# A change to a kernel

A Trainium2 kernel in raw Bass. Each change is traced through the code before it is run; then its result is given, and at the end why.

## The inputs

The reference program's inputs, by name, type and shape:

~~~text
x: float32 [50000, 128]
src: int32 [50000]
dst: int32 [50000]
edge_attr_70: float32 [50000, 70]
edge_weight: float32 [50000]
L0_gnn_W_self0: float32 [128, 128]
L0_gnn_W_neigh0: float32 [128, 128]
L0_gnn_b0: float32 [128]
L0_gnn_W_self1: float32 [128, 128]
L0_gnn_W_neigh1: float32 [128, 128]
L0_gnn_b1: float32 [128]
L1_gnn_Wf: float32 [449, 128]
L1_gnn_bf: float32 [128]
L1_gnn_Wq: float32 [128, 128]
L1_gnn_Wk: float32 [128, 128]
L1_gnn_Wa: float32 [128, 1]
L1_gnn_Wu: float32 [128, 128]
L1_gnn_bu: float32 [128]
L2_gnn_W: float32 [128, 128]
L2_gnn_b: float32 [128]
L2_gnn_bn_gamma: float32 [128]
L2_gnn_bn_beta: float32 [128]
L2_gnn_ln_gamma: float32 [128]
L2_gnn_ln_beta: float32 [128]
L3_gnn_W: float32 [3, 128, 128]
L3_gnn_b: float32 [3, 128]
~~~

## The kernel

This version passes the check below. Parts that the changes do not touch are left out, as marked.

~~~python
from contextlib import ExitStack
import concourse.bass as bass
from concourse import mybir
F32 = mybir.dt.float32
BF16 = mybir.dt.bfloat16
F16 = mybir.dt.float16
I32 = mybir.dt.int32
ALU = mybir.AluOpType
ACT = mybir.ActivationFunctionType
AX = mybir.AxisListType
P = 128
N_REAL = 50000
D = 128
TILES = 392
NP = TILES * P
STEPS = 2 * TILES
# ... lines 17 to 24 stand in the diff
EF = 65
ZW = 130
EPS = 1e-5
WARM = 16
CHUNKS = [(c * P, min(P, TILES - c * P)) for c in range((TILES + P - 1) // P)]
class Signal:
    def __init__(self, handle, base=WARM):
        self.sem, self.base = handle, base
    def at(self, n):
        return n + self.base
    def advance(self, n):
        self.base += n
class Chain:
    def __init__(self, signal, eng, rounds=0, per_round=0):
        self.counter, self.eng, self.start, self.n = signal, eng, rounds * per_round, 0
    def mark(self, ins):
        ins.then_inc(self.counter.sem, 1)
        self.n += 1
        return self.counter.at(self.start + self.n)
    def wait(self, value=None):
        self.eng.wait_ge(self.counter.sem, self.counter.at(self.start + self.n) if value is None else value)
class Signals:
    def __init__(self, make):
        self.all = []
        def sig(name):
            self.all.append(make(name))
# ... lines 51 to 56 stand in the diff
        self.in_t = sig("in_t")
        self.in_copied = sig("in_copied")
        self.mm_done = sig("mm_done")
        self.mm_read = sig("mm_read")
        self.mm2_done = sig("mm2_done")
        self.out_ready = sig("out_ready")
        self.x_ready = sig("x_ready")
        self.h_ready = sig("h_ready")
# ... lines 65 to 84 left out
def setup(k, ctx):
    nc = k.nc
    def sb(name, shape, dt=F32):
        return ctx.enter_context(nc.sbuf_tensor(name, shape, dt))
    def sig(name, base=WARM):
        return Signal(ctx.enter_context(nc.semaphore(name)), base)
    def dram(name, shape, dt=F32):
        return nc.dram_tensor(name, shape, dt, kind="Internal").ap()
    k.ps = ctx.enter_context(nc.psum_tensor("ps", [P, 8, 512], F32))
    k.ident = sb("ident", [P, P])
    k.iota = sb("iota", [P, P])
    k.w = {n: sb("w_" + n, [P, P]) for n in
           ("self0", "neigh0", "self1", "neigh1", "ni", "nj", "ea", "q", "k", "u", "gcn", "g0", "g1", "g2")}
    k.wf_diff = sb("wf_diff", [P, P])
    k.wa = sb("w_a", [P, 1])
    k.bf = sb("b_f", [P, 1])
    k.b = {n: sb("b_" + n, [P, GT, D]) for n in
# ... lines 102 to 123 stand in the diff
    k.rec = {"dst": dram("rec_dst", [NP, 4]), "src": dram("rec_src", [NP, 2])}
# ... lines 125 to 130 stand in the diff
    k.s = Signals(sig)
    k.norm_signals = [[sig(f"{name}{n}") for n in range(2)] for name in
                      ("bn_ready", "stat_ready", "root_ready", "inverse_ready", "factors_ready")]
    return k
def constants_and_loads(k, ins):
    nc, s = k.nc, k.s
    wf = ins["L1_gnn_Wf"]
    loads = [(k.w["self0"][:, :], ins["L0_gnn_W_self0"]), (k.w["neigh0"][:, :], ins["L0_gnn_W_neigh0"]),
# ... lines 139 to 143 left out
             (k.w["g0"][:, :], ins["L3_gnn_W"][0]), (k.w["g1"][:, :], ins["L3_gnn_W"][1]),
             (k.w["g2"][:, :], ins["L3_gnn_W"][2]), (k.wa[:, :], ins["L1_gnn_Wa"]),
             (k.bf[:, :], ins["L1_gnn_bf"].rearrange("(d a) -> d a", a=1)),
             (k.bn_rows[:, 0, :], ins["L2_gnn_bn_gamma"].rearrange("(a d) -> a d", a=1)),
             (k.bn_rows[:, 1, :], ins["L2_gnn_bn_beta"].rearrange("(a d) -> a d", a=1))]
    biases = {"b0": ins["L0_gnn_b0"], "b1": ins["L0_gnn_b1"], "u": ins["L1_gnn_bu"], "gcn": ins["L2_gnn_b"],
              "ln_g": ins["L2_gnn_ln_gamma"], "ln_b": ins["L2_gnn_ln_beta"],
# ... lines 151 to 156 stand in the diff
        made = ctx.enter_context(nc.semaphore("consts_made"))
# ... lines 158 to 169 stand in the diff
            pool.iota(diff_i[:, :], pattern=[[1, P]], base=0, channel_multiplier=-1).then_inc(made, 1)
            for n in range(8):
                pool.dma_start(k.z[n * P:(n + 1) * P, 0:D], ins["x"][0:P, :]).then_inc(k.pool_dma[n].sem, 16)
                k.pool_dma[n].base = 16
            for n in range(8):
                pool.wait_ge(k.pool_dma[n].sem, 16)
            both = [signal for pair in k.norm_signals for signal in pair]
            for signal in k.s.all + both + [k.dve_chain]:
                pool.sem_inc(signal.sem, WARM)
        @block.vector
        def _(dve):
            dve.wait_ge(made, 2)
            dve.tensor_copy(k.iota[:, :], lane_i[:, :])
# ... lines 183 to 189 stand in the diff
            dve.tensor_tensor(k.w["ni"][:, :], k.w["ni"][:, :], k.wf_diff[:, :], ALU.add)
            dve.tensor_tensor(k.w["nj"][:, :], k.w["nj"][:, :], k.wf_diff[:, :], ALU.subtract)
def prepare(k, ins):
    with ExitStack() as ctx:
        starts = {o: ctx.enter_context(k.nc.sbuf_tensor("starts_" + o, [P, TILES + 1], F32))
                  for o in ("src", "dst")}
        order_edges(k, ins, starts)
        for n, o in enumerate(("src", "dst")):
            plan_steps(k, n, o, starts[o])
def order_edges(k, ins, starts):
    nc, s = k.nc, k.s
    keys = ("src", "dst")
    with ExitStack() as ctx:
        def sb(name, shape, dt=F32):
            return ctx.enter_context(nc.sbuf_tensor(name, shape, dt))
        def sem(name):
            return ctx.enter_context(nc.semaphore(name))
# ... lines 207 to 220 left out
        before = sb("before", [P, P], BF16)
# ... lines 222 to 224 left out
        onehot = sb("onehot_tile", [P, 2, 2, TILES], BF16)
        lane_hot = sb("lane_hot", [P, 2, 4, P], BF16)
        products = sb("products", [P, 2, GT, TILES], BF16)
        rec = {"dst": sb("recs_dst", [P, TILES, 4]), "src": sb("recs_src", [P, TILES, 2])}
# ... lines 229 to 233 left out
        staged = {"dst": sb("staged_dst", [P, 2, GT, 4]), "src": sb("staged_src", [P, 2, GT, 2])}
        iotas, loaded, prepared = sem("iotas"), sem("loaded"), sem("prepared")
        above_ready, counted, starts_read = sem("above_ready"), sem("counted"), sem("starts_read")
# ... lines 237 to 239 left out
        with nc.Block() as block:
            @block.sync
            def _(sp):
                sp.dma_start(k.edge_src[:, :], ins["src"].rearrange("(p t) -> p t", p=P)).then_inc(loaded, 16)
                sp.dma_start(k.edge_dst[:, :], ins["dst"].rearrange("(p t) -> p t", p=P)).then_inc(loaded, 16)
                sp.dma_start(ew[:, :], ins["edge_weight"].rearrange("(p t) -> p t", p=P)).then_inc(loaded, 16)
                sp.wait_ge(loaded, 48)
            @block.gpsimd
            def _(pool):
                pool.iota(bins_i[:, :], pattern=[[1, TILES + 1]], base=0, channel_multiplier=0).then_inc(iotas, 1)
                pool.iota(tri_i[:, :], pattern=[[1, P]], base=0, channel_multiplier=-1).then_inc(iotas, 1)
                pool.iota(edge_i[:, :], pattern=[[1, TILES]], base=0, channel_multiplier=TILES).then_inc(iotas, 1)
            @block.vector
            def _(dve):
# ... lines 254 to 260 left out
                dve.tensor_copy(rec["src"][:, :, 1], edge_i[:, :])
# ... lines 262 to 265 left out
                dve.tensor_scalar(lane_i[:, :], node_i["dst"][:, :], 127, None, ALU.bitwise_and)
                dve.tensor_copy(rec["src"][:, :, 0], node_i["src"][:, :])
                dve.tensor_copy(rec["dst"][:, :, 0], node_i["dst"][:, :])
                dve.tensor_copy(rec["dst"][:, :, 1], node_i["src"][:, :])
                c.mark(dve.tensor_copy(rec["dst"][:, :, 2], ew[:, :]))
                c.mark(dve.tensor_copy(part_b[:, :], ew[:, :]))
                c.wait()
# ... lines 273 to 276 left out
                c.wait()
                c.mark(dve.tensor_tensor(rest[0][:, :], ew[:, :], ew_part[0][:, :], ALU.subtract))
                c.wait()
                c.mark(dve.tensor_copy(part_b[:, :], rest[0][:, :]))
                c.wait()
                c.mark(dve.tensor_copy(ew_part[1][:, :], part_b[:, :]))
                c.wait()
                c.mark(dve.tensor_tensor(rest[1][:, :], rest[0][:, :], ew_part[1][:, :], ALU.subtract))
                c.wait()
                c.mark(dve.tensor_copy(part_b[:, :], rest[1][:, :]))
                c.wait()
                ins_ = c.mark(dve.tensor_copy(ew_part[2][:, :], part_b[:, :]))
                c.wait()
                dve.sem_inc(prepared, 1)
                k.dve_chain.advance(c.n)
        with nc.Block() as block:
            @block.vector
            def _(dve):
                with dve.Fori(0, TILES // 2) as it:
                    for n in range(4):
                        o, t = keys[n % 2], it * 2 + n // 2
                        dve.wait_ge(s.step_done.sem, s.step_done.at(it * 4 + n - 3))
                        dve.tensor_scalar(above[:, n, :], bins[:, :], tile_f[o][:, bass.ds(t, 1)], None,
                                          ALU.is_gt).then_inc(s.onehot_ready.sem, 1)
                for n, o in enumerate(keys):
                    dve.wait_ge(s.step_done.sem, s.step_done.at(2 * TILES))
                    dve.tensor_copy(starts[o][:, :], count_ps[o])
            @block.tensor
            def _(pe):
                def count(it, n, first):
                    pe.wait_ge(s.onehot_ready.sem, s.onehot_ready.at(it * 4 + n + 1))
                    pe.matmul(count_ps[keys[n % 2]], ones[:, :], above[:, n, :], start=first, stop=True,
                              skip_group_check=True).then_inc(s.step_done.sem, 1)
                for n in range(4):
                    count(0, n, n < 2)
                with pe.Fori(1, TILES // 2) as it:
                    for n in range(4):
                        count(it, n, False)
# ... lines 315 to 318 left out
        with nc.Block() as block:
            @block.vector
            def _(dve):
# ... lines 322 to 365 left out
                c.wait()
# ... lines 367 to 372 left out
            def _(act):
                act.wait_ge(k.dve_chain.sem, k.dve_end)
                act.activation(k.dinv_w[:, :], k.dinv_w[:, :], ACT.Sqrt)
                act.activation(k.dinv_c[:, :], k.dinv_c[:, :], ACT.Sqrt)
            @block.tensor
            def _(pe):
# ... lines 379 to 399 left out
            def _(pool):
                with pool.Fori(0, GROUPS // 2) as it:
                    for half in range(2):
                        g = it * 2 + half
                        pool.wait_ge(k.dve_chain.sem, k.dve_chain.at(g * 6 + 6))
                        pool.sem_inc(k.pool_pass, 1)
                        for n, o in enumerate(keys):
                            for q in range(GT):
                                pool.indirect_dma_start(
                                    k.rec[o], bass.IndirectOffsetOnAxis(ap=place[:, half, n, q:q + 1], axis=0),
                                    staged[o][:, half, q, :], None).then_inc(k.pool_dma[half].sem, 16)
                for half in range(2):
                    pool.wait_ge(k.pool_dma[half].sem, k.pool_dma[half].at(128 * GROUPS // 2))
# ... lines 413 to 420 left out
def plan_steps(k, number, o, starts):
    nc, s = k.nc, k.s
    with ExitStack() as ctx:
        def sb(name, shape, dt=F32):
            return ctx.enter_context(nc.sbuf_tensor(f"{name}_{o}", shape, dt))
        def sem(name):
            return ctx.enter_context(nc.semaphore(f"{name}_{o}"))
        width = 4 if o == "dst" else 2
        half = STEPS // 2
        recs = sb("sorted", [P, TILES, width])
# ... lines 431 to 442 left out
        ik = sb("ik", [P, STEPS])
        jk = sb("jk", [P, STEPS])
        jk128 = sb("jk128", [P, STEPS])
        row = sb("row", [1, 6, STEPS])
        row_i = sb("row_i", [1, 3, STEPS], I32)
        ls_row = sb("ls_row", [1, 512])
        trash_i = sb("trash_i", [1, STEPS], I32)
        loaded, iotas, ready, transposed, copied = (sem(n) for n in ("recs", "iotas_p", "chosen_r", "trans", "copied"))
        summed, last_ready, last_out, last_in = (sem(n) for n in ("summed", "last_r", "last_out", "last_in"))
        cols = k.rel[o]
        values = [recs[:, :, 0]] + ([recs[:, :, 2]] if o == "dst" else [])
        with nc.Block() as block:
            @block.sync
            def _(sp):
                sp.dma_start(recs[:, :, :], k.rec[o].rearrange("(p t) c -> p t c", p=P)).then_inc(loaded, 16)
                sp.wait_ge(last_ready, 1)
                for c in range(4):
                    sp.dma_start(k.last_step_dram[number, c * P:(c + 1) * P].rearrange("(p a) -> p a", a=1),
                                 last[:, 0, c:c + 1]).then_inc(last_out, 16)
                sp.wait_ge(last_out, 64)
                sp.dma_start(ls_row[:, :], k.last_step_dram[number:number + 1, :]).then_inc(last_in, 16)
                sp.wait_ge(last_in, 16)
                sp.wait_ge(loaded, 16)
            @block.gpsimd
            def _(pool):
# ... lines 468 to 474 stand in the diff
                c = Chain(k.dve_chain, dve)
                dve.wait_ge(iotas, 4)
                dve.tensor_copy(k_f[:, :], k_i[:, :])
# ... lines 478 to 483 stand in the diff
                c.wait()
                c.mark(dve.tensor_scalar(thr[:, 1, :], thr[:, 0, :], -float(P), None, ALU.add))
                c.wait()
                for a in range(2):
                    for n in range(4):
                        c.mark(dve.tensor_scalar(junk[:, :], starts[:, 1:TILES + 1], thr[:, a, n:n + 1], 0.0,
                                                 ALU.is_le, ALU.add, accum_out=last[:, a, n:n + 1]))
                        c.wait()
                c.mark(dve.tensor_tensor(last[:, 0, :], last[:, 0, :], index[:, :], ALU.add))
                c.mark(dve.scalar_tensor_tensor(last[:, 1, :], last[:, 1, :], -1.0, index[:, :], ALU.add, ALU.add))
                c.wait()
                dve.sem_inc(last_ready, 1)
                for n, (_, size) in enumerate(CHUNKS):
                    dve.tensor_scalar(gt[:, n, :], k_f[:, :], last[:, 0, n:n + 1], None, ALU.is_gt)
                    c.mark(dve.tensor_scalar(le[:, n, :], k_f[:, :], last[:, 0, n:n + 1], None, ALU.is_le))
                    c.wait()
                    c.mark(dve.scalar_tensor_tensor(chosen[:, n, :], k_f[:, :], last[:, 1, n:n + 1], le[:, n, :],
                                                    ALU.is_gt, ALU.mult))
                c.wait()
                dve.sem_inc(ready, 1)
                dve.wait_ge(transposed, len(values))
                for v in range(len(values)):
                    for n, (_, size) in enumerate(CHUNKS):
                        to = (node_t, w_t)[v]
                        c.mark(dve.tensor_copy(to[0:size, n, :], k.ps[0:size, v, n * P:(n + 1) * P]))
                c.wait()
                dve.sem_inc(copied, 1)
                dve.wait_ge(summed, 1)
                for h in range(2):
                    c.mark(dve.tensor_copy(ik[:, h * half:(h + 1) * half], k.ps[:, 2 + h, 0:half]))
# ... lines 514 to 520 stand in the diff
                c.mark(dve.tensor_copy(row[:, 2, :], trash_i[:, :]))
                c.wait()
                c.mark(dve.tensor_scalar(jk128[:, :], jk[:, :], float(P), None, ALU.mult))
                dve.tensor_tensor(row[:, 3, :], jk[0:1, :], row[:, 2, :], ALU.subtract)
                c.mark(dve.tensor_copy(row_i[:, 0, :], row[:, 1, :]))
                c.wait()
                for h in range(2):
                    cut = slice(h * half, (h + 1) * half)
                    dve.tensor_tensor(k.rel[o][:, cut], k.ps[:, 4 + h, 0:half], jk128[:, cut], ALU.subtract)
                    if o == "dst":
                        dve.tensor_copy(k.weight[:, cut], k.ps[:, 6 + h, 0:half])
                c.mark(dve.tensor_scalar(row_i[:, 2, :], row[:, 1, :], float(-(-65536 // SLOTS)), None, ALU.mult))
# ... lines 533 to 555 stand in the diff
                pe.wait_ge(loaded, 16)
                for v, value in enumerate(values):
                    for n, (first, size) in enumerate(CHUNKS):
                        mm = pe.transpose(k.ps[0:size, v, n * P:(n + 1) * P], value[:, first:first + size],
                                          k.ident[:, :])
                    mm.then_inc(transposed, 1)
                pe.wait_ge(ready, 1)
                pe.wait_ge(copied, 1)
                for h in range(2):
                    cut = slice(h * half, (h + 1) * half)
                    jobs = [(2, ones, gt), (4, node_t, chosen)] + ([(6, w_t, chosen)] if o == "dst" else [])
                    for bank, lhs, rhs in jobs:
                        for n, (_, size) in enumerate(CHUNKS):
                            l = ones[0:size, :] if lhs is ones else lhs[0:size, n, :]
# ... lines 570 to 664 stand in the diff
    def turn(it, r, groups=None):
        for p, part in enumerate(parts):
            g, slot, rnd = it * RING + (r - p), (r - p) % RING, it - (1 if r < p else 0)
            if groups is None or 0 <= g < groups:
                part(g, slot, rnd)
    for r in range(RING):
        turn(0, r, GROUPS)
# ... lines 672 to 676 left out
def node_pass(k, loads, stores, engines, tallies):
    nc, s = k.nc, k.s
    with nc.Block() as block:
        @block.sync
        def _(sp):
            def body(g, r, it):
                sp.wait_ge(k.pool_dma[r].sem, k.pool_dma[r].at(it * (16 * len(stores))))
                sp.sem_inc(k.sp_pass, 1)
                for buf, table, *cols in loads:
                    c = cols[0] if cols else D
                    sp.dma_start(buf[:, r, :, 0:c], rows(table, g * GT, GT)[:, :, 0:c]
                                 ).then_inc(k.sp_dma[r].sem, 16)
            by_groups(sp, body)
        @block.gpsimd
        def _(pool):
            def body(g, r, it):
                pool.wait_ge(s.out_ready.sem, s.out_ready.at(g + 1))
                pool.sem_inc(k.pool_pass, 1)
                for buf, table in stores:
                    pool.dma_start(rows(table, g * GT, GT), buf[:, r]).then_inc(k.pool_dma[r].sem, 16)
            by_groups(pool, body)
            for r in range(RING):
                pool.wait_ge(k.pool_dma[r].sem, k.pool_dma[r].at(16 * len(stores) * (GROUPS // RING)))
# ... lines 700 to 706 left out
    for signal, n in tallies:
# ... lines 708 to 710 left out
class Norm:
    def __init__(self, k, ctx, number=0):
        self.k = k
        self.bn, self.stat, self.root_sig, self.inverse, self.factor = (x[number] for x in k.norm_signals)
        def sb(name, shape):
            return ctx.enter_context(k.nc.sbuf_tensor(k.name(name), shape, F32))
        self.stats, self.mv = sb("bn_stats", [P, RING, GT, 6]), sb("mean_var", [P, RING, GT, 2])
        self.root, self.scale = sb("root", [P, RING, GT]), sb("rstd", [P, RING, GT])
        self.shift = sb("shift", [P, RING, GT])
    def statistics(self, dve, x, g, r):
# ... lines 721 to 723 left out
        dve.sem_inc(self.k.dve_pass, 1)
# ... lines 725 to 731 left out
    def factors(self, dve, g, r, extra=None):
        n = 2 if extra is not None else 1
        dve.wait_ge(self.root_sig.sem, self.root_sig.at(g + 1))
        dve.reciprocal(self.scale[:, r, :], self.root[:, r, :]).then_inc(self.inverse.sem, 1)
# ... lines 736 to 740 left out
        dve.scalar_tensor_tensor(self.shift[:, r, :], self.mv[:, r, :, 0], -1.0, self.scale[:, r, :],
                                 ALU.mult, ALU.mult).then_inc(self.factor.sem, 1)
    def apply(self, act, g, r, out, x, func):
        act.wait_ge(self.factor.sem, self.factor.at(g + 1))
        for q in range(GT):
            ins = act.activation(out[:, r, q, :], x[:, r, q, :], func, bias=self.shift[:, r, q:q + 1],
                                 scale=self.scale[:, r, q:q + 1])
# ... lines 748 to 751 left out
def ring_buffer(k, ctx, name, width=D):
    return ctx.enter_context(k.nc.sbuf_tensor(k.name(name), [P, RING, GT, width], F32))
def pair_buffer(k, ctx, name):
    return ctx.enter_context(k.nc.sbuf_tensor(k.name(name), [P, 2, GT, D], F32))
def bank(k, n):
    return k.ps[:, n, :].rearrange("p (t d) -> p t d", t=GT)
def norm_pass(k, x, out):
    s = k.s
    with ExitStack() as ctx:
        xb, hb = ring_buffer(k, ctx, "x"), ring_buffer(k, ctx, "h")
        norm = Norm(k, ctx)
        def vector(dve):
            def stats(g, r, it):
                dve.wait_ge(k.sp_dma[r].sem, k.sp_dma[r].at((it + 1) * 16))
# ... lines 766 to 776 left out
def sage_pass(k, h, w_self, w_neigh, bias, out, x=None, x_out=None):
    s = k.s
    with ExitStack() as ctx:
# ... lines 780 to 785 left out
        loads = [(hb, h), (ab, k.agg)] + ([(xb, x)] if x is not None else [])
# ... lines 787 to 789 left out
        def scalar(act):
            def copy(g, r, it):
                b = r % 2
                landed(act, r, it)
                act.wait_ge(s.h_t.sem, s.h_t.at(bank_free(g, r)))
                for q in range(GT):
                    ins = act.activation(mean[:, b, q, :], ab[:, r, q, :], ACT.Copy,
                                         scale=k.mean_scale[:, bass.ds(g * GT + q, 1)])
                ins.then_inc(s.part_ready.sem, 1)
                act.wait_ge(s.in_t.sem, s.in_t.at(g + 1))
                act.wait_ge(s.mm_done.sem, s.mm_done.at(bank_free(g, r)))
                act.copy(h_t[:, b], bank(k, b)).then_inc(s.in_copied.sem, 1)
# ... lines 802 to 811 left out
        def tensor(pe):
            def turn(g, r, it):
# ... lines 814 to 835 left out
        def vector(dve):
            def copy(g, r, it):
                b = r % 2
                dve.wait_ge(s.h_t.sem, s.h_t.at(g + 1))
                dve.wait_ge(s.mm_done.sem, s.mm_done.at(bank_free(g, r)))
                dve.tensor_copy(a_t[:, b], bank(k, 2 + b)).then_inc(s.h_copied.sem, 1)
            def add(g, r, it):
# ... lines 843 to 861 left out
def attention_pass(k, h, x, x_out, out):
    s = k.s
    with ExitStack() as ctx:
# ... lines 865 to 870 left out
        loads = [(hb, h), (ab, k.agg_src, D + 1), (xb, x)]
        def landed(eng, r, it):
            eng.wait_ge(k.sp_dma[r].sem, k.sp_dma[r].at((it + 1) * (16 * len(loads))))
        def scalar(act):
# ... lines 875 to 884 left out
            def scaled(g, r, it):
                act.wait_ge(s.mm2_done.sem, s.mm2_done.at(g + 1))
                for q in range(GT):
                    ins = act.activation(ob[:, r, q, :], bank(k, 6 + r % 2)[:, q, :], ACT.Copy,
                                         scale=k.dinv_w[:, bass.ds(g * GT + q, 1)])
                ins.then_inc(s.out_ready.sem, 1)
            by_groups(act, first, lambda g, r, it: None, normed, lambda g, r, it: None, scaled)
        def tensor(pe):
            def turn(g, r, it):
# ... lines 894 to 923 left out
        def vector(dve):
            def add(g, r, it):
# ... lines 926 to 943 left out
            def copy(g, r, it):
                b = r % 2
                dve.wait_ge(s.h_t.sem, s.h_t.at(g + 1))
                dve.wait_ge(s.mm2_done.sem, s.mm2_done.at(bank_free(g, r)))
                dve.tensor_copy(n_t[:, b], bank(k, 2 + b)).then_inc(s.h_copied.sem, 1)
# ... lines 949 to 953 left out
def elu_pass(k, table, out):
    s, nc = k.s, k.nc
    with ExitStack() as ctx:
# ... lines 957 to 960 left out
        def vector(dve):
            dve.memset(ones[:, :], 1.0).then_inc(ones_ready, 1)
            def first(g, r, it):
# ... lines 964 to 966 left out
                for q in range(GT):
                    ins = dve.scalar_tensor_tensor(tb[:, r, q, :], ab[:, r, q, :],
# ... lines 969 to 1015 left out
def batch_factors(k):
    nc = k.nc
    with ExitStack() as ctx:
        def sb(name, shape):
            return ctx.enter_context(nc.sbuf_tensor(name, shape, F32))
# ... lines 1021 to 1025 left out
        with nc.Block() as block:
            @block.vector
            def _(dve):
# ... lines 1029 to 1056 left out
            def _(act):
                act.wait_ge(var_ready, 1)
                act.activation(sq[:, :], sq[:, :], ACT.Sqrt, bias=k.eps[0:1, 0:1]).then_inc(root_ready, 1)
            @block.tensor
            def _(pe):
                pe.wait_ge(rows_ready, 1)
                pe.matmul(k.ps[:, 2, 0:2 * D], ones[:, :], factor[:, :, :].rearrange("p n d -> p (n d)"),
                          start=True, stop=True).then_inc(spread, 1)
def batch_pass(k, o, x, x_out, out):
    s = k.s
    with ExitStack() as ctx:
        eb, xb, yb, ob = (ring_buffer(k, ctx, n) for n in ("o", "x", "y", "out"))
        inner, outer = Norm(k, ctx, 0), Norm(k, ctx, 1)
        def vector(dve):
# ... lines 1071 to 1079 left out
            def add(g, r, it):
# ... lines 1081 to 1100 left out
def gcn_pass(k, table, w, bias, out, x=None):
    s = k.s
    with ExitStack() as ctx:
# ... lines 1104 to 1106 left out
        loads = [(ab, k.agg), (tb, table)] + ([(xb, x)] if x is not None else [])
        def landed(eng, r, it):
            eng.wait_ge(k.sp_dma[r].sem, k.sp_dma[r].at((it + 1) * (16 * len(loads))))
        def vector(dve):
            def add(g, r, it):
                landed(dve, r, it)
                dve.tensor_tensor(ab[:, r], ab[:, r], tb[:, r], ALU.add).then_inc(s.first_add.sem, 1)
            def finish(g, r, it):
                dve.wait_ge(s.mm_done.sem, s.mm_done.at(g + 1))
                for q in range(GT):
                    ins = dve.scalar_tensor_tensor(tb[:, r, q, :], bank(k, 4 + r % 2)[:, q, :],
# ... lines 1118 to 1125 left out
            def copy(g, r, it):
                act.wait_ge(s.in_t.sem, s.in_t.at(g + 1))
                act.wait_ge(s.mm_done.sem, s.mm_done.at(bank_free(g, r)))
                act.copy(sum_t[:, r % 2], bank(k, r % 2)).then_inc(s.in_copied.sem, 1)
# ... lines 1130 to 1159 left out
    scale = float(D) ** -0.5
    with ExitStack() as ctx:
        def sb(name, shape, dt=F32):
            return ctx.enter_context(nc.sbuf_tensor(name, shape, dt))
# ... lines 1164 to 1166 left out
        staged = sb("staged_ij", [P, 2, 2, GT], I32)
# ... lines 1168 to 1177 left out
        ps = k.ps
# ... lines 1179 to 1265 left out
                def stage(g, b, it):
                    act.wait_ge(k.pool_dma[b].sem, k.pool_dma[b].at(it * (16 * 2 * GT)))
                    act.copy(staged[:, b, 0, :], k.edge_src[:, bass.ds(g * GT, GT)])
                    act.copy(staged[:, b, 1, :], k.edge_dst[:, bass.ds(g * GT, GT)]
                             ).then_inc(s.idx_staged.sem, 1)
                def copy(g, b, it):
                    act.wait_ge(s.in_t.sem, s.in_t.at(g + 1))
                    act.copy(ni_t[:, b, :], ps[:, B_NI, :]).then_inc(s.in_copied.sem, 1)
                    act.copy(ea_t[0:EF, b, :], ps[0:EF, B_EA, :]).then_inc(s.in_copied.sem, 1)
# ... lines 1275 to 1295 left out
                def copy(g, b, it):
                    dve.wait_ge(s.in_t.sem, s.in_t.at(g + 1))
                    dve.tensor_copy(nj_t[:, b, :], ps[:, B_NJ, :]).then_inc(s.in_copied.sem, 1)
                    dve.wait_ge(k.sp_dma[b].sem, k.sp_dma[b].at((it + 1) * 16))
                    dve.tensor_scalar(mask[:, b, :], ea[:, b, :, 0], 8.0, None, ALU.is_lt
                                      ).then_inc(s.mask_ready.sem, 1)
# ... lines 1302 to 1337 left out
        for signal, n in ((s.in_t, 1), (s.in_copied, 3), (s.h_t, 1), (s.mm_done, 1), (s.k_ready, 1),
                          (s.g_ready, 1), (s.u_ready, 1), (s.idx_staged, 1), (s.q_ready, 1),
                          (s.exp_ready, 1), (s.a_ready, 2), (s.mask_ready, 1), (s.f_ready, 1),
                          (s.prod_ready, 1), (s.um_ready, 1), (s.z_ready, 1), (k.dve_chain, 2)):
# ... lines 1342 to 1345 left out
    def name(text):
        k.names += 1
        return f"{text}_{k.names}"
# ... lines 1349 to 1376 left out
        for n, step in enumerate(steps[:stop]):
# ... lines 1378 to 1384 left out
def kernel(**inputs):
# ... lines 1386 to 1390 left out
    for name in NAMES:
# ... lines 1392 to 1397 left out
        ins[name] = nc.dram_tensor(name, a.shape, mybir.dt.from_np(a.dtype), kind="ExternalInput").ap()
# ... lines 1399 to 1402 left out
~~~

## The check

Each version is built for the chip and then run in the instruction-level simulator with its race detector on. The run must end, and the outputs must be finite and agree with the reference within bounds. A version can fail by a data race, a semaphore race, a deadlock, NaN or inf, wrong values, a read of memory that it has not written, or a refusal by the build. The simulator fills memory that was never written with NaN and refuses most reads of bytes that still belong to an earlier tile. The race detector takes semaphore waits and drains, with what follows from them, as order. Queue order serves between TensorE's matmuls and transposes, except in the row-tile case below; on another engine it does not order a compute instruction's write after an earlier compute instruction's read, whatever the distance. It also counts as data races, when nothing orders them, two engines on one PSUM bank and 32-partition quadrant, reads included; two matmuls from different row tiles of one tiling mode into one bank and quadrant; and two Pool instructions in which different Q7 cores both read or both write the same 16 partitions, the cores being counted from each operand's start partition. A wait on an engine's compute instruction covers its earlier compute instructions. Most reads of SBUF or PSUM bytes last written under another tensor's name are refused, padding included.

## Change 1, to the kernel above

~~~diff
--- before.py
+++ after.py
@@ -17,8 +17,10 @@
 GT = 4
 GROUPS = TILES // GT
 RING = 7
-SPG = 8
-SGROUPS = STEPS // SPG
+SPARE = 16
+HALF = 4
+REGION = 8
+SPT = 16
 SLOTS = RING * GT
 LANDING = 2
 EA = 70
@@ -51,6 +53,7 @@
             return self.all[-1]
         self.tiles_ready = sig("tiles_ready")
         self.idx_staged = sig("idx_staged")
+        self.cols_staged = sig("cols_staged")
         self.onehot_ready = sig("onehot_ready")
         self.step_done = sig("step_done")
         self.acc_done = sig("acc_done")
@@ -102,22 +105,22 @@
            ("b0", "b1", "u", "gcn", "ln_g", "ln_b", "g0", "g1", "g2", "bn_a", "bn_b")}
     k.bn_rows = sb("bn_rows", [1, 2, D])
     k.eps = sb("eps", [P, 1])
-    k.rel = {o: sb("rel_" + o, [P, STEPS + GT]) for o in ("dst", "src")}
-    k.keep = {o: sb("keep_" + o, [P, STEPS]) for o in ("dst", "src")}
-    k.weight = sb("weight_dst", [P, STEPS + GT])
-    k.idx = {o: sb("idx_" + o, [P, TILES], I32) for o in ("dst", "src")}
+    k.rel = {o: sb("rel_" + o, [P, STEPS + SPT]) for o in ("dst", "src")}
+    k.keep = {o: sb("keep_" + o, [P, STEPS + SPT]) for o in ("dst", "src")}
+    k.weight = sb("weight_dst", [P, STEPS + SPT])
+    k.idx = {o: sb("idx_" + o, [P, TILES + SLOTS], I32) for o in ("dst", "src")}
     k.edge_src = sb("edge_src", [P, TILES], I32)
     k.edge_dst = sb("edge_dst", [P, TILES], I32)
     k.ctl_slot = {o: sb("ctl_slot_" + o, [1, STEPS], I32) for o in ("dst", "src")}
-    k.ctl_out = {o: sb("ctl_out_" + o, [1, STEPS], I32) for o in ("dst", "src")}
-    k.ctl_ready = {o: sb("ctl_ready_" + o, [1, SGROUPS], I32) for o in ("dst", "src")}
+    k.ctl_out = {o: sb("ctl_out_" + o, [1, 2, STEPS // 2], I32) for o in ("dst", "src")}
+    k.ctl_ready = {o: sb("ctl_ready_" + o, [1, STEPS // REGION], I32) for o in ("dst", "src")}
     k.ctl_free = {o: sb("ctl_free_" + o, [1, GROUPS], I32) for o in ("dst", "src")}
     k.mean_scale = sb("mean_scale", [P, TILES])
     k.dinv_w = sb("dinv_w", [P, TILES])
     k.dinv_c = sb("dinv_c", [P, TILES])
     k.table = [dram(f"table{n}", [NP, D]) for n in range(2)]
-    k.agg = dram("agg", [NP + SPG * P, D])
-    k.agg_src = dram("agg_src", [NP + SPG * P, ZW])
+    k.agg = dram("agg", [NP + SPARE * P, D])
+    k.agg_src = dram("agg_src", [NP + SPARE * P, ZW])
     k.z = dram("z", [NP, ZW])
     k.res = [dram(f"residual{n}", [NP, D]) for n in range(2)]
     k.elu_out = dram("elu_out", [NP, D])
@@ -125,6 +128,8 @@
     k.last_step_dram = dram("last_step", [2, 512])
     k.sp_dma = [sig(f"sp_dma{n}", 0) for n in range(8)]
     k.pool_dma = [sig(f"pool_dma{n}", 0) for n in range(8)]
+    k.sp_store = [sig(f"sp_store{n}", 0) for n in range(SPT // HALF)]
+    k.act_store = [sig(f"act_store{n}", 0) for n in range(SPT // HALF)]
     k.dve_chain = sig("dve_chain")
     k.pool_pass, k.dve_pass, k.sp_pass = (ctx.enter_context(nc.semaphore(n)) for n in
                                           ("pool_pass", "dve_pass", "sp_pass"))
@@ -151,6 +156,10 @@
               "g0": ins["L3_gnn_b"][0], "g1": ins["L3_gnn_b"][1], "g2": ins["L3_gnn_b"][2]}
     for name, b in biases.items():
         loads.append((k.b[name][:, 0, :], b.partition_broadcast(P)))
+    sp_loads = loads[len(k.act_store):]
+    sp_signals = k.sp_store + [k.sp_dma[n % 8] for n in range(len(sp_loads) - len(k.sp_store))]
+    for signal in k.act_store + sp_signals:
+        signal.advance(16)
     with ExitStack() as ctx:
         lane_i = ctx.enter_context(nc.sbuf_tensor("lane_i", [P, P], I32))
         diff_i = ctx.enter_context(nc.sbuf_tensor("diff_i", [P, P], I32))
@@ -158,12 +167,16 @@
         block = ctx.enter_context(nc.Block())
         @block.sync
         def _(sp):
-            for n, (to, of) in enumerate(loads):
-                sp.dma_start(to, of).then_inc(k.sp_dma[n % 8].sem, 16)
-            for n in range(8):
-                count = len(loads[n::8])
-                sp.wait_ge(k.sp_dma[n].sem, 16 * count)
-                k.sp_dma[n].base = 16 * count
+            for signal, (to, of) in zip(sp_signals, sp_loads):
+                sp.dma_start(to, of).then_inc(signal.sem, 16)
+            for signal in k.sp_store + k.sp_dma:
+                sp.wait_ge(signal.sem, signal.base)
+        @block.scalar
+        def _(act):
+            for signal, (to, of) in zip(k.act_store, loads):
+                act.dma_start(to, of).then_inc(signal.sem, 16)
+            for signal in k.act_store:
+                act.wait_ge(signal.sem, signal.base)
         @block.gpsimd
         def _(pool):
             pool.iota(lane_i[:, :], pattern=[[1, P]], base=0, channel_multiplier=0).then_inc(made, 1)
@@ -183,7 +196,9 @@
             dve.tensor_scalar(k.ident[:, :], diff_i[:, :], 0.0, None, ALU.is_equal)
             dve.memset(k.eps[:, :], EPS)
             for n in range(8):
-                dve.wait_ge(k.sp_dma[n].sem, 16 * len(loads[n::8]))
+                dve.wait_ge(k.sp_dma[n].sem, k.sp_dma[n].base)
+            for signal in k.sp_store + k.act_store:
+                dve.wait_ge(signal.sem, signal.base)
             for name in biases:
                 for t in range(1, GT):
                     dve.tensor_copy(k.b[name][:, t, :], k.b[name][:, 0, :])
@@ -468,7 +483,7 @@
                 pool.iota(k_i[:, :], pattern=[[1, STEPS]], base=0, channel_multiplier=0).then_inc(iotas, 1)
                 pool.iota(thr_i[:, :], pattern=[[P * P, 4]], base=P - 1, channel_multiplier=P).then_inc(iotas, 1)
                 pool.iota(index_i[:, :], pattern=[[P, 4]], base=0, channel_multiplier=1).then_inc(iotas, 1)
-                pool.iota(trash_i[:, :], pattern=[[0, STEPS // SPG], [1, SPG]], base=TILES,
+                pool.iota(trash_i[:, :], pattern=[[0, STEPS // SPARE], [1, SPARE]], base=TILES,
                           channel_multiplier=0).then_inc(iotas, 1)
             @block.vector
             def _(dve):
@@ -478,6 +493,8 @@
                 dve.tensor_copy(index[:, :], index_i[:, :])
                 dve.memset(ones[:, :], 1.0)
                 dve.memset(k.rel[o][:, STEPS:], -1.0)
+                dve.memset(k.keep[o][:, STEPS:], 0.0)
+                dve.memset(k.idx[o][:, TILES:], 0)
                 if o == "dst":
                     dve.memset(k.weight[:, STEPS:], 0.0)
                 c.mark(dve.tensor_copy(thr[:, 0, :], thr_i[:, :]))
@@ -514,7 +531,7 @@
                 c.wait()
                 c.mark(dve.tensor_tensor(jk[:, :], k_f[:, :], ik[:, :], ALU.subtract))
                 dve.memset(k.keep[o][:, 0:1], 0.0)
-                dve.tensor_tensor(k.keep[o][:, 1:], ik[:, 1:], ik[:, 0:STEPS - 1], ALU.not_equal)
+                dve.tensor_tensor(k.keep[o][:, 1:STEPS], ik[:, 1:], ik[:, 0:STEPS - 1], ALU.not_equal)
                 dve.memset(row[:, 0, STEPS - 1:STEPS], 1.0)
                 dve.tensor_tensor(row[:, 0, 0:STEPS - 1], ik[0:1, 1:], ik[0:1, 0:STEPS - 1], ALU.is_equal)
                 dve.tensor_scalar(row[:, 1, :], ik[0:1, :], float(TILES - 1), None, ALU.min)
@@ -533,23 +550,27 @@
                 c.wait()
                 c.mark(dve.tensor_scalar(row_i[:, 2, :], row_i[:, 2, :], 16, None, ALU.arith_shift_right))
                 c.wait()
-                dve.scalar_tensor_tensor(k.ctl_slot[o][:, :], row_i[:, 2, :], -float(SLOTS), row_i[:, 0, :],
-                                         ALU.mult, ALU.add)
+                c.mark(dve.scalar_tensor_tensor(row_i[:, 2, :], row_i[:, 2, :], -float(SLOTS), row_i[:, 0, :],
+                                                ALU.mult, ALU.add))
+                c.wait()
+                row_width = D if o == "dst" else ZW
+                dve.tensor_scalar(k.ctl_slot[o][:, :], row_i[:, 2, :], float(row_width), None, ALU.mult)
                 c.mark(dve.tensor_tensor(row[:, 4, :], row[:, 3, :], row[:, 0, :], ALU.mult))
                 c.mark(dve.tensor_scalar(row_i[:, 1, :], row_i[:, 0, :], 2, None, ALU.arith_shift_right))
                 c.wait()
                 c.mark(dve.tensor_tensor(row[:, 5, :], row[:, 4, :], row[:, 2, :], ALU.add))
-                dve.tensor_scalar(k.ctl_ready[o][:, :], row_i[:, 1, SPG - 1::SPG], 1.0 + LANDING, None,
+                dve.tensor_scalar(k.ctl_ready[o][:, :], row_i[:, 1, REGION - 1::REGION], 1.0 + LANDING, None,
                                   ALU.add)
                 c.wait()
-                dve.tensor_copy(k.ctl_out[o][:, :], row[:, 5, :])
+                for parity in range(2):
+                    dve.tensor_scalar(k.ctl_out[o][:, parity, :], row[:, 5, parity::2], float(P), None, ALU.mult)
                 dve.wait_ge(last_in, 16)
                 lag = SLOTS // GT
                 dve.memset(k.ctl_free[o][:, 0:lag], 0)
                 dve.tensor_scalar(k.ctl_free[o][:, lag:], ls_row[:, GT - 1:(GROUPS - lag) * GT:GT], 1.0, None,
                                   ALU.add)
                 dve.wait_ge(loaded, 16)
-                dve.tensor_copy(k.idx[o][:, :], recs[:, :, 1])
+                dve.tensor_copy(k.idx[o][:, 0:TILES], recs[:, :, 1])
                 k.dve_chain.advance(c.n)
             @block.tensor
             def _(pe):
@@ -570,95 +591,154 @@
                             mm = pe.matmul(k.ps[:, bank + h, 0:half], l, rhs[0:size, n, cut],
                                            start=(n == 0), stop=(n == len(CHUNKS) - 1))
                 mm.then_inc(summed, 1)
+def level(k, pool, signals):
+    top = max(signal.base for signal in signals)
+    for signal in signals:
+        if signal.base < top:
+            pool.sem_inc(signal.sem, top - signal.base)
+            signal.base = top
+    return top
 def sum_over_nodes(k, o, table, width, out, weighted=False):
     nc, s = k.nc, k.s
     cols = D if width == D else D + 1
+    turns = STEPS // SPT
+    counted = (s.onehot_ready, s.step_done, s.acc_done)
+    top = max(signal.base for signal in counted)
     with ExitStack() as ctx:
-        ring = ctx.enter_context(nc.sbuf_tensor(k.name("ring"), [P, SLOTS, width], F32))
-        acc = ctx.enter_context(nc.sbuf_tensor(k.name("acc"), [P, SPG, width], F32))
-        hot = ctx.enter_context(nc.sbuf_tensor(k.name("hot"), [P, SPG, P], F32))
-        staged = ctx.enter_context(nc.sbuf_tensor(k.name("staged"), [P, RING, GT], I32))
+        def sb(name, shape, dt=F32):
+            return ctx.enter_context(nc.sbuf_tensor(k.name(name), shape, dt))
+        ring = sb("ring", [P, SLOTS * width])
+        acc = sb("acc", [P, SPT, width])
+        hot = sb("hot", [P, 2 * HALF, P])
+        staged = sb("staged", [P, 2, SLOTS], I32)
+        rel, keep = sb("rel_now", [P, SPT]), sb("keep_now", [P, SPT])
+        weight = sb("weight_now", [P, SPT])
         block = ctx.enter_context(nc.Block())
-        @block.scalar
-        def _(act):
-            with act.Fori(0, GROUPS // RING) as it:
-                for r in range(RING):
-                    act.wait_ge(k.pool_dma[r].sem, k.pool_dma[r].at(it * (GT * 16)))
-                    act.copy(staged[:, r, :], k.idx[o][:, bass.ds((it * RING + r) * GT, GT)]
-                             ).then_inc(s.idx_staged.sem, 1)
         @block.gpsimd
         def _(pool):
+            level(k, pool, counted)
+            def stage(turn, b):
+                pool.tensor_copy(staged[:, b, :], k.idx[o][:, bass.ds(turn * SLOTS, SLOTS)]
+                                 ).then_inc(s.idx_staged.sem, 1)
             def announce(rounds, r):
                 pool.wait_ge(k.pool_dma[r].sem, k.pool_dma[r].at(rounds * (GT * 16)))
                 pool.sem_inc(s.tiles_ready.sem, 1)
-            with pool.Fori(0, GROUPS // RING) as it:
-                for r in range(RING):
-                    g = it * RING + r
-                    free = pool.value_load(k.ctl_free[o][0:1, bass.ds(g, 1)], min_val=0, max_val=STEPS)
-                    announce(it + (1 if r >= LANDING else 0), (r - LANDING) % RING)
-                    pool.wait_ge(s.step_done.sem, s.step_done.at(free))
-                    pool.sem_inc(k.pool_pass, 1)
-                    pool.wait_ge(s.idx_staged.sem, s.idx_staged.at(g + 1))
-                    pool.sem_inc(k.pool_pass, 1)
-                    for q in range(GT):
-                        pool.indirect_dma_start(
-                            ring[:, r * GT + q, :], None, table,
-                            bass.IndirectOffsetOnAxis(ap=staged[:, r, q:q + 1], axis=0)
-                        ).then_inc(k.pool_dma[r].sem, 16)
+            stage(0, 0)
+            with pool.Fori(0, GROUPS // RING // 2) as pair:
+                for b in range(2):
+                    it = pair * 2 + b
+                    for r in range(RING):
+                        g = it * RING + r
+                        free = pool.value_load(k.ctl_free[o][0:1, bass.ds(g, 1)], min_val=0, max_val=STEPS)
+                        announce(it + (1 if r >= LANDING else 0), (r - LANDING) % RING)
+                        if r == LANDING:
+                            stage(it + 1, 1 - b)
+                        if r == 0:
+                            pool.wait_ge(s.idx_staged.sem, s.idx_staged.at(it + 1))
+                            pool.sem_inc(k.pool_pass, 1)
+                        pool.wait_ge(s.step_done.sem, s.step_done.at(free))
+                        pool.sem_inc(k.pool_pass, 1)
+                        for q in range(r * GT, (r + 1) * GT):
+                            pool.indirect_dma_start(
+                                ring[:, q * width:(q + 1) * width], None, table,
+                                bass.IndirectOffsetOnAxis(ap=staged[:, b, q:q + 1], axis=0)
+                            ).then_inc(k.pool_dma[r].sem, 16)
             for r in range(RING - LANDING, RING):
                 announce(GROUPS // RING, r)
         @block.vector
         def _(dve):
-            def onehot(step, slot):
-                dve.wait_ge(s.step_done.sem, s.step_done.at(step - SPG + 1))
-                scale = (k.weight[:, bass.ds(step, 1)], ALU.mult) if weighted else (None, ALU.bypass)
-                dve.tensor_scalar(hot[:, slot, :], k.iota[:, :], k.rel[o][:, bass.ds(step, 1)], scale[0],
-                                  ALU.is_equal, scale[1]).then_inc(s.onehot_ready.sem, 1)
-            dve.memset(acc[:, SPG - 1, :], 0.0)
-            for q in range(GT):
-                onehot(q, q)
-            with dve.Fori(0, SGROUPS) as m:
-                for q in range(SPG):
-                    step = m * SPG + q
-                    onehot(step + GT, (q + GT) % SPG)
-                    dve.wait_ge(s.step_done.sem, s.step_done.at(step + 1))
-                    dve.wait_ge(s.acc_done.sem, s.acc_done.at(step))
-                    dve.wait_ge(k.sp_dma[q].sem, k.sp_dma[q].at(m * 16))
-                    dve.scalar_tensor_tensor(acc[:, q, 0:cols], acc[:, (q - 1) % SPG, 0:cols],
-                                             k.keep[o][:, bass.ds(step, 1)], k.ps[:, q % 4, 0:cols],
-                                             ALU.mult, ALU.add).then_inc(s.acc_done.sem, 1)
+            def onehots(half, staged_count, done):
+                if staged_count is not None:
+                    dve.wait_ge(s.cols_staged.sem, staged_count)
+                dve.wait_ge(s.step_done.sem, done)
+                for n in range(HALF):
+                    q = (half * HALF + n) % SPT
+                    scale = (weight[:, q:q + 1], ALU.mult) if weighted else (None, ALU.bypass)
+                    dve.tensor_scalar(hot[:, q % (2 * HALF), :], k.iota[:, :], rel[:, q:q + 1], scale[0],
+                                      ALU.is_equal, scale[1]).then_inc(s.onehot_ready.sem, 1)
+            dve.memset(acc[:, SPT - 1, :], 0.0)
+            onehots(0, s.cols_staged.at(1), top)
+            with dve.Fori(0, turns) as it:
+                now = dve.snap(it * SPT + top)
+                count = [dve.snap(now + q) if q else now for q in range(SPT + 1)]
+                regions = dve.snap(it * 2 + s.cols_staged.base)
+                stored = dve.snap(it * (HALF // 2 * 16) + k.sp_store[0].base)
+                for half in range(SPT // HALF):
+                    region = {1: 2, 3: 3}.get(half)
+                    onehots(half + 1, regions + region if region else None, count[half * HALF])
+                    dve.wait_ge(k.sp_store[half].sem, stored)
+                    dve.wait_ge(k.act_store[half].sem, stored)
+                    for n in range(HALF):
+                        q = half * HALF + n
+                        dve.wait_ge(s.step_done.sem, count[q + 1])
+                        dve.wait_ge(s.acc_done.sem, count[q])
+                        dve.scalar_tensor_tensor(acc[:, q, 0:cols], acc[:, (q - 1) % SPT, 0:cols],
+                                                 keep[:, q:q + 1], k.ps[:, q % 8, 0:cols],
+                                                 ALU.mult, ALU.add).then_inc(s.acc_done.sem, 1)
         @block.tensor
         def _(pe):
-            with pe.Fori(0, SGROUPS) as m:
+            with pe.Fori(0, turns * 2) as m:
+                now = pe.snap(m * REGION + top)
                 need = pe.value_load(k.ctl_ready[o][0:1, bass.ds(m, 1)], min_val=1, max_val=GROUPS + LANDING)
+                places = nc.values_load_multi_w_load_instructions(
+                    k.ctl_slot[o][0:1, bass.ds(m * REGION, REGION)], engines=[pe.engine], min_val=0,
+                    max_val=(SLOTS - 1) * width, skip_runtime_bounds_check_because="worked out by plan_steps")[1]
                 pe.wait_ge(s.tiles_ready.sem, s.tiles_ready.at(need))
-                for q in range(SPG):
-                    step = m * SPG + q
-                    slot = pe.value_load(k.ctl_slot[o][0:1, bass.ds(step, 1)], min_val=0, max_val=SLOTS - 1)
-                    pe.wait_ge(s.onehot_ready.sem, s.onehot_ready.at(step + 1))
-                    pe.wait_ge(s.acc_done.sem, s.acc_done.at(step - 3))
-                    pe.matmul(k.ps[:, q % 4, 0:cols], hot[:, q, :],
-                              ring[:, bass.ds(slot, 1), 0:cols].rearrange("p a d -> p (a d)"),
+                for q in range(REGION):
+                    if q % HALF == 0:
+                        pe.wait_ge(s.onehot_ready.sem, now + (q + HALF))
+                        pe.wait_ge(s.acc_done.sem, now + (q - HALF))
+                    pe.matmul(k.ps[:, q, 0:cols], hot[:, q, :], ring[:, bass.ds(places[q], cols)],
                               start=True, stop=True).then_inc(s.step_done.sem, 1)
         @block.sync
         def _(sp):
-            with sp.Fori(0, SGROUPS) as m:
-                for q in range(SPG):
-                    step = m * SPG + q
-                    to = sp.value_load(k.ctl_out[o][0:1, bass.ds(step, 1)], min_val=0, max_val=TILES + SPG - 1)
-                    sp.wait_ge(s.acc_done.sem, s.acc_done.at(step + 1))
-                    sp.sem_inc(k.sp_pass, 1)
-                    sp.dma_start(out[bass.ds(to * P, P), 0:cols], acc[:, q, 0:cols]
-                                 ).then_inc(k.sp_dma[q].sem, 16)
-            for q in range(SPG):
-                sp.wait_ge(k.sp_dma[q].sem, k.sp_dma[q].at(SGROUPS * 16))
+            with sp.Fori(0, turns) as it:
+                now = sp.snap(it * SPT + top)
+                for region in range(2):
+                    rows_to = nc.values_load_multi_w_load_instructions(
+                        k.ctl_out[o][0:1, 0, bass.ds((it * 2 + region) * HALF, HALF)], engines=[sp.engine],
+                        min_val=0, max_val=NP + SPARE * P - P, skip_runtime_bounds_check_because="worked out by plan_steps")[1]
+                    for n, to in enumerate(rows_to):
+                        q = region * REGION + 2 * n
+                        sp.wait_ge(s.acc_done.sem, now + (q + 1))
+                        sp.sem_inc(k.sp_pass, 1)
+                        sp.dma_start(out[bass.ds(to, P), 0:cols], acc[:, q, 0:cols]
+                                     ).then_inc(k.sp_store[q // HALF].sem, 16)
+            for half in range(SPT // HALF):
+                sp.wait_ge(k.sp_store[half].sem, k.sp_store[half].at(turns * (HALF // 2 * 16)))
+        @block.scalar
+        def _(act):
+            def stage_columns(step, region):
+                cut = slice(region * REGION, (region + 1) * REGION)
+                act.copy(rel[:, cut], k.rel[o][:, bass.ds(step, REGION)])
+                if weighted:
+                    act.copy(weight[:, cut], k.weight[:, bass.ds(step, REGION)])
+                act.copy(keep[:, cut], k.keep[o][:, bass.ds(step, REGION)]).then_inc(s.cols_staged.sem, 1)
+            for region in range(2):
+                stage_columns(region * REGION, region)
+            with act.Fori(0, turns) as it:
+                now = act.snap(it * SPT + top)
+                for region in range(2):
+                    rows_to = nc.values_load_multi_w_load_instructions(
+                        k.ctl_out[o][0:1, 1, bass.ds((it * 2 + region) * HALF, HALF)], engines=[act.engine],
+                        min_val=0, max_val=NP + SPARE * P - P, skip_runtime_bounds_check_because="worked out by plan_steps")[1]
+                    for n, to in enumerate(rows_to):
+                        q = region * REGION + 2 * n + 1
+                        act.wait_ge(s.acc_done.sem, now + (q + 1))
+                        act.dma_start(out[bass.ds(to, P), 0:cols], acc[:, q, 0:cols]
+                                      ).then_inc(k.act_store[q // HALF].sem, 16)
+                    stage_columns((it + 1) * SPT + region * REGION, region)
+            for half in range(SPT // HALF):
+                act.wait_ge(k.act_store[half].sem, k.act_store[half].at(turns * (HALF // 2 * 16)))
         for r in range(RING):
             k.pool_dma[r].advance(GT * 16 * (GROUPS // RING))
-        for q in range(SPG):
-            k.sp_dma[q].advance(SGROUPS * 16)
-        s.idx_staged.advance(GROUPS)
+        for half in range(SPT // HALF):
+            k.sp_store[half].advance(turns * (HALF // 2 * 16))
+            k.act_store[half].advance(turns * (HALF // 2 * 16))
+        s.idx_staged.advance(GROUPS // RING + 1)
+        s.cols_staged.advance(2 * turns + 2)
         s.tiles_ready.advance(GROUPS + LANDING)
-        s.onehot_ready.advance(STEPS + GT)
+        s.onehot_ready.advance(STEPS + HALF)
         s.step_done.advance(STEPS)
         s.acc_done.advance(STEPS)
 def by_groups(eng, *parts):
~~~

### Trace

1. The hunks in order.
- Constants: SPG and SGROUPS go; SPARE=16, HALF=4, REGION=8, SPT=16 come.
- Signals gain `cols_staged`.
- `rel`, `keep` and `weight` become 800 wide and `idx` 420. `ctl_out` becomes [1,2,392] and `ctl_ready` stays [1,98]. `agg` and `agg_src` get 16 spare tiles.
- Four `sp_store` and four `act_store` semaphores are added, and constant loads are split between SP and ACT.
- `plan_steps`: trash pattern of period 16, memsets of the tails, `ctl_slot` times width, `ctl_out` split by parity and times 128.
- New `level`. `sum_over_nodes` is rewritten: Pool stages indices, ACT stages columns and stores odd steps, SP stores even steps, and PE uses eight banks.

2. Constant loads. `sp_loads = loads[len(k.act_store):]` drops four. The signals are four `sp_store`, then `sp_dma[n % 8]`, so the lengths match in `zip`. Every `advance(16)` runs before the block is built, so `signal.base` is already the full total in the waits of SP, ACT and DVE. DVE waits for all three families before it reads weights. These semaphores start with base 0 and are not in the WARM loop, while `cols_staged` is in `s.all` and is warmed. All eight store signals leave with base 16.

3. Planned arrays. The trash pattern is 49×16 = 784 values, 392..407. `ctl_out` peaks at 407·128 = 52096, and `max_val` is 50176+2048-128 = 52096; rows to 52224 exist. `row[:, 5, parity::2]` has 392 entries, and step 8R+2n+parity sits at index 4R+n, which is what `bass.ds((it * 2 + region) * HALF, HALF)` reads. The added `row_i[:, 2, :]` write is marked and followed by `c.wait()` before `ctl_slot` reads it. The slot maximum is 27·130 = 3510, exact in fp32. `row_width` ties dst to D and src to ZW; the calls are left out, but `rec["src"]` carries edge numbers and `agg_src` is ZW wide, which fits. The tails of `keep` and `idx` are written by memset before staging reads them.

4. Do the unequal bases make `level` a semaphore race? `top` is the maximum of the three. Take a second call: onehot base T, the others T-4, since a call adds 788 against 784. Pool adds 4 to `step_done` and to `acc_done`. DVE's `onehots(0, ..., top)` waits `step_done` ≥ T. PE cannot increment before it sees `onehot_ready` ≥ T+4, so only Pool's increment meets that wait. For `acc_done`, DVE itself waits `count[0]` = T before its first accumulate, so PE's wait for T at q=4 is met by Pool alone. In a first call `acc_done` is raised from further down in the same way.

5. The remaining case is `onehot_ready` below `step_done`. DVE could then increment beside Pool, and with a gap of at most 4 PE's wait could be met with or without Pool's increment. In the counting blocks printed, both get 4·196 = 784. The later uses and advances in `order_edges` are left out. The printed lines show no inequality in that direction, and each call moves `onehot_ready` further ahead.

6. PE against DVE. At m, q=0, PE waits onehots to 8m+4 and `acc_done` to 8m-4. Banks 0..3 were last read by accumulates 8m-8..8m-5, all counted by 8m-4. At q=4 it waits 8m, covering banks 4..7 (8m-4..8m-1). For hot slots, `onehots(half+1)` waits `count[half * HALF]`; at half=1 it fills slots 0..3, whose matmuls 0..3 are done at count 4. DVE reads a bank only after `count[q + 1]`, and PE is then in another bank or held. No same-bank overlap remains.

7. Can this cycle? PE half h needs onehots(h), made in DVE iteration h-1 before accumulate h-1, and accumulates up to half h-2. DVE iteration h first needs matmuls of half h-1, which accumulate h-1 already required. The chain moves forward. Pool: the need of an 8-step region reaches group G, while the free waits before that announcement reach the last use of group G-6. Region tiles move at most 7, so they start no lower than G-2.

8. Column staging. Before the loop ACT stages two regions. DVE waits +1, then it·2+2 at half 1 for region 1, and it·2+3 at half 3 for the next region 0. Is a column overwritten while it is in use? ACT restages region 0 after its wait for q=7, `acc_done` ≥ now+8. DVE's reads of `rel` 0..7 and `keep` 0..7 precede that increment. Region 1 follows q=15, now+16. The unmarked `rel` and `weight` copies precede the marked `keep` copy, and a wait on it covers them. At it=48 it reads columns 784..799, inside 800. Total 2+98 = 100, matching `advance(2 * turns + 2)`.

9. Stores. Per turn each half has two even and two odd steps, so 32 per semaphore. `stored`, it·32+16 in the first call, serves both families because their bases move equally. The DMA page of the Trainium skill warns that two DMAs in flight on one semaphore can fill each other's count. Here no turn-it store of a half can be issued until DVE has passed the wait for all of the earlier turn, so the count is full and exact. It also orders repeated writes to trash tile 392+q. Real tiles are written once. The final waits take 49·32.

10. The first accumulate reads `acc[:, 15]` after the memset. The marked onehots follow the memset, PE waits on them, and DVE waits `step_done`, so the order comes round. Later neighbours use `count[q]`.

11. Index staging. `stage(it + 1, 1 - b)` runs at r=2, after announcements at r=0 and r=1 waited for turn it-1's slots 5 and 6; slots 0..4 were waited for earlier. All readers of `staged[1-b]` have landed. `idx_staged.at(it + 1)` is waited at r=0: 1 at it=0, 14 at it=13; total 15. The last copy reads 392..419, zeros. Pool touches only SBUF, with int32 both sides and start partition 0.

12. Resources. `acc` is 16·130·4 = 8320 bytes against 4160 before, the rest a few hundred, so growth is small. DVE snaps about twenty values and PE loads nine; the Trainium skill does not say what the register limit is. A matmul writes at most 129 fp32, inside a bank. ACT may issue DMAs.

13. Weighing: no fault is established. The riskiest access is ACT's overwrite of `rel` and `keep`, closed by `act.wait_ge(s.acc_done.sem, now + (q + 1))` at q=7 and q=15. The residual doubt is the hidden base of `onehot_ready` at the first `level`, and register pressure. The forecast is a pass.

Verdict before the run: it passes the check (chance of passing: 77 in 100).

### Result

The version passed the check.

## Why change 1 passed

A near version failed with a data race:

~~~text
RaceCondition: Single-core race (core 0)
WRITE(agg) without proper synchronization with prior op WRITE(agg) that updates sp_store0 to 32, but this WRITE only waited on sp_store0 >= 16. Both are SDMA packets (numbered per (queue, engine) ring, over the whole run, in the order their producers registered them): prior is packets on HWDGE queue of SP (qSPDynamicHW) engines 0,1,2,3,4,5,6,7,8,9,10,11,12,13,14,15 (#137 on engine 0); current is packets on HWDGE queue of SP (qSPDynamicHW) engines 0,1,2,3,4,5,6,7,8,9,10,11,12,13,14,15 (#141 on engine 0): same ring (engine 0), but no packet from #137 up to (not including) #141 carries DMB or WB, [cut]
[cut]
~~~

From that version to this one:

~~~diff
--- before.py
+++ after.py
@@ -18,5 +18,5 @@
 GROUPS = TILES // GT
 RING = 7
-SPARE = 8
+SPARE = 16
 HALF = 4
 REGION = 8
~~~

The easiest place to break is the store to a trash tile, which many steps overwrite. Steps with no finished tile write tile 392 plus the step modulo `SPARE`. With `SPARE = 16`, two such stores are a whole turn apart, with the same q. They therefore share queue, `acc` slot and semaphore. DVE passes `dve.wait_ge(k.sp_store[half].sem, stored)`, with `stored` equal to it·32+16 in the first call, before that half's accumulates. SP then waits on `acc_done`, so the earlier store has landed.

With `SPARE = 8`, steps 0 and 8 of one turn both name tile 392. Step 0 raises `sp_store0` from 16 to 32. Before step 8, DVE has waited only for 16 on that semaphore, as the message says: "only waited on sp_store0 >= 16". The message names the prior store by its value 32; step 8 as the later one is likely. Both ride SP's queue, and the message adds that the shared ring carries no barrier between them. The DMA page agrees that the same queue does not order two DMAs' writes.

The rule comes from the message and that page; the fix from `SPARE` matching `SPT`.

On a chip. No chip run of this version is shown, and a pass in the simulator leaves that open.

The trace in hindsight. The forecast was right. Step 9 decided it: full counts per half, which "also orders repeated writes to trash tile 392+q"; step 3 had supplied the 16-tile period. It did not say that this needs a period of at least 16, the steps of `SPT`.

Step 5 is false in "each call moves `onehot_ready` further ahead": `level` first equalises the bases, then 788 against 784 leaves a lead of 4 each time. It does not grow.

Steps 3 and 5 rested partly on left-out lines: the calls, and later advances in `order_edges`. The pass settles for this build and simulator the doubts about the first `level` and about registers.

To carry over. When stores are spread over several semaphores and discarded results go to rotating spare rows, check that two stores to the same spare row are separated by a full-count wait on the earlier store's own semaphore. Here the spare period must be at least the turn of 16 steps after which those waits recur.
